# A change to a kernel

A Trainium2 kernel in Tile. Each change is traced through the code before it is run; then its result is given, and at the end why.

## The reference

~~~python
import numpy as np
import jax
import jax.numpy as jnp
def _softmax(x, axis=-1):
    return jax.nn.softmax(x, axis=axis)
def _gelu(x):
    return jax.nn.gelu(x, approximate=True)
def _silu(x):
    return jax.nn.silu(x)
def _sigmoid(x):
    return jax.nn.sigmoid(x)
def _layernorm(x, axis=-1, eps=1e-05):
    m = jnp.mean(x, axis=axis, keepdims=True)
    v = jnp.var(x, axis=axis, keepdims=True)
    return (x - m) / jnp.sqrt(v + eps)
def _scatter_add(tgt, idx, src, axis=0):
    return tgt.at[idx].add(src)
def _segment_sum(src, seg, n):
    return jax.ops.segment_sum(src, seg, n)
kernel_name = 'mk_prb_d1_jaxref_r4_58ec1c'
def setup_inputs(seed: int=0):
    np.random.seed(seed)
    _w = jnp.asarray
    def _L0_attn_setup():
        import jax, jax.numpy as jnp
        import numpy as np
        NUM_HEADS = 16
        D_MODEL = 256
        HEAD_DIM = D_MODEL // NUM_HEADS
        EPS = 1e-06
        def _feature_map(x):
            return jax.nn.elu(x) + 1.0
        key = jax.random.key(seed)
        ks = jax.random.split(key, 9)
        B, S, D = (4, 2048, D_MODEL)
        scale = 1.0 / np.sqrt(D)
        inputs_q = jax.random.normal(ks[0], (B, S, D), dtype=jnp.float32)
        Wq = jax.random.normal(ks[1], (D, D), dtype=jnp.float32) * scale
        Wk = jax.random.normal(ks[2], (D, D), dtype=jnp.float32) * scale
        Wv = jax.random.normal(ks[3], (D, D), dtype=jnp.float32) * scale
        Wo = jax.random.normal(ks[4], (D, D), dtype=jnp.float32) * scale
        bq = jnp.zeros((D,), jnp.float32)
        bk = jnp.zeros((D,), jnp.float32)
        bv = jnp.zeros((D,), jnp.float32)
        bo = jnp.zeros((D,), jnp.float32)
        return {'inputs_q': inputs_q, 'Wq': Wq, 'bq': bq, 'Wk': Wk, 'bk': bk, 'Wv': Wv, 'bv': bv, 'Wo': Wo, 'bo': bo}
    _L0_attn_in = _L0_attn_setup()
    def _L0_ffn_setup():
        import jax, jax.numpy as jnp
        import numpy as np
        MODEL_DIM = 256
        HIDDEN = 512
        NUM_GROUPS = 2
        EXPERTS_PER_GP = 4
        NUM_EXPERTS = NUM_GROUPS * EXPERTS_PER_GP
        TOP_K = 2
        B, T = (2, 512)
        def _swiglu(x):
            a, b = jnp.split(x, 2, axis=-1)
            return jax.nn.silu(a) * b
        key = jax.random.key(seed)
        ks = jax.random.split(key, 7)
        s = 0.02
        return {'x': jax.random.normal(ks[0], (B, T, MODEL_DIM), jnp.float32), 'w_in': jax.random.normal(ks[1], (HIDDEN * 2, MODEL_DIM), jnp.float32) * s, 'w_out': jax.random.normal(ks[2], (MODEL_DIM, HIDDEN), jnp.float32) * s, 'w1': jax.random.normal(ks[3], (HIDDEN * 2, MODEL_DIM), jnp.float32) * s, 'w2': jax.random.normal(ks[4], (NUM_EXPERTS, MODEL_DIM, HIDDEN), jnp.float32) * s, 'wg': jax.random.normal(ks[5], (NUM_GROUPS, MODEL_DIM), jnp.float32) * s, 'we': jax.random.normal(ks[6], (NUM_EXPERTS, MODEL_DIM), jnp.float32) * s, 'gb': jnp.zeros((NUM_GROUPS,), jnp.float32), 'eb': jnp.zeros((NUM_EXPERTS,), jnp.float32)}
    _L0_ffn_in = _L0_ffn_setup()
    _d = {'L0_attn_inputs_q': _L0_attn_in['inputs_q'], 'L0_attn_Wq': _L0_attn_in['Wq'], 'L0_attn_bq': _L0_attn_in['bq'], 'L0_attn_Wk': _L0_attn_in['Wk'], 'L0_attn_bk': _L0_attn_in['bk'], 'L0_attn_Wv': _L0_attn_in['Wv'], 'L0_attn_bv': _L0_attn_in['bv'], 'L0_attn_Wo': _L0_attn_in['Wo'], 'L0_attn_bo': _L0_attn_in['bo'], 'L0_ffn_w_in': _L0_ffn_in['w_in'], 'L0_ffn_w_out': _L0_ffn_in['w_out'], 'L0_ffn_w1': _L0_ffn_in['w1'], 'L0_ffn_w2': _L0_ffn_in['w2'], 'L0_ffn_wg': _L0_ffn_in['wg'], 'L0_ffn_we': _L0_ffn_in['we'], 'L0_ffn_gb': _L0_ffn_in['gb'], 'L0_ffn_eb': _L0_ffn_in['eb']}
    _x0 = _d['L0_attn_inputs_q']
    _d['L0_attn_inputs_q'] = jax.random.normal(jax.random.fold_in(jax.random.key(seed), 1), (16, 512, 256), dtype=_x0.dtype)
    del _x0
    return _d
def reference(L0_attn_inputs_q, L0_attn_Wq, L0_attn_bq, L0_attn_Wk, L0_attn_bk, L0_attn_Wv, L0_attn_bv, L0_attn_Wo, L0_attn_bo, L0_ffn_w_in, L0_ffn_w_out, L0_ffn_w1, L0_ffn_w2, L0_ffn_wg, L0_ffn_we, L0_ffn_gb, L0_ffn_eb):
    def _L0_attn_ref(inputs_q, Wq, bq, Wk, bk, Wv, bv, Wo, bo):
        import jax, jax.numpy as jnp
        import numpy as np
        NUM_HEADS = 16
        D_MODEL = 256
        HEAD_DIM = D_MODEL // NUM_HEADS
        EPS = 1e-06
        def _feature_map(x):
            return jax.nn.elu(x) + 1.0
        B, S, D = inputs_q.shape
        H, Dh = (NUM_HEADS, HEAD_DIM)
        q = (inputs_q @ Wq + bq).reshape(B, S, H, Dh)
        k = (inputs_q @ Wk + bk).reshape(B, S, H, Dh)
        v = (inputs_q @ Wv + bv).reshape(B, S, H, Dh)
        q = _feature_map(q)
        k = _feature_map(k)
        kv = jnp.einsum('bkhd,bkhm->bhdm', k, v)
        out = jnp.einsum('bqhd,bhdm->bqhm', q, kv)
        normalizer = jnp.einsum('bqhd,bkhd->bqh', q, k)
        normalizer = jnp.maximum(normalizer, EPS)
        out = out / normalizer[..., None]
        out = out.reshape(B, S, D)
        return out @ Wo + bo
    def _L0_ffn_ref(x, w_in, w_out, w1, w2, wg, we, gb, eb):
        import jax, jax.numpy as jnp
        import numpy as np
        MODEL_DIM = 256
        HIDDEN = 512
        NUM_GROUPS = 2
        EXPERTS_PER_GP = 4
        NUM_EXPERTS = NUM_GROUPS * EXPERTS_PER_GP
        TOP_K = 2
        B, T = (2, 512)
        def _swiglu(x):
            a, b = jnp.split(x, 2, axis=-1)
            return jax.nn.silu(a) * b
        Bs, Ts, C = x.shape
        S = Bs * Ts
        flat = x.reshape(S, C)
        shared = _swiglu(flat @ w_in.T) @ w_out.T
        g_probs = jax.nn.softmax(flat @ wg.T + gb, axis=-1)
        g_idx = jnp.argmax(g_probs, axis=-1)
        e_logits = flat @ we.T + eb
        egid = jnp.arange(NUM_EXPERTS) // EXPERTS_PER_GP
        masked = jnp.where(g_idx[:, None] == egid[None, :], e_logits, -jnp.inf)
        e_probs = jax.nn.softmax(masked, axis=-1)
        g_prob = jnp.take_along_axis(g_probs, g_idx[:, None], axis=1)
        p_expert = e_probs * g_prob
        topv, topi = jax.lax.top_k(p_expert, TOP_K)
        w_se = jnp.zeros((S, NUM_EXPERTS), x.dtype).at[jnp.arange(S)[:, None], topi].add(topv)
        h = _swiglu(flat @ w1.T)
        routed = jnp.zeros_like(shared)
        for e in range(NUM_EXPERTS):
            routed = routed + h * w_se[:, e:e + 1] @ w2[e].T
        return (shared + routed).reshape(Bs, Ts, C)
    x = L0_attn_inputs_q
    xn = _layernorm(x, axis=-1)
    x = x + _L0_attn_ref(xn, L0_attn_Wq, L0_attn_bq, L0_attn_Wk, L0_attn_bk, L0_attn_Wv, L0_attn_bv, L0_attn_Wo, L0_attn_bo) + _L0_ffn_ref(xn, L0_ffn_w_in, L0_ffn_w_out, L0_ffn_w1, L0_ffn_w2, L0_ffn_wg, L0_ffn_we, L0_ffn_gb, L0_ffn_eb)
    return x
_drawn_inputs = setup_inputs
def setup_inputs(seed=0):
    import zlib
    import numpy as np
    out = dict(_drawn_inputs(seed))
    spreads = {'L0_attn_bq': (0.0, 2.0),
     'L0_attn_bk': (0.0, 2.0),
     'L0_attn_bv': (0.0, 0.8),
     'L0_attn_bo': (0.0, 0.8),
     'L0_ffn_gb': (0.0, 0.8),
     'L0_ffn_eb': (0.0, 0.8)}
    factors = {'L0_attn_Wq': 55.32,
     'L0_attn_Wk': 28.52,
     'L0_ffn_w1': 8.0,
     'L0_ffn_w2': 8.0,
     'L0_ffn_wg': 8.0,
     'L0_ffn_we': 8.0,
     'L0_attn_Wv': 8.0,
     'L0_attn_Wo': 5.575,
     'L0_ffn_w_in': 8.0,
     'L0_ffn_w_out': 8.0}
    for name, (base, spread) in spreads.items():
        noise = np.random.default_rng([zlib.crc32(name.encode()), seed]).standard_normal(out[name].shape)
        drawn = base * np.exp(spread * noise) if base else spread * noise
        out[name] = jnp.asarray(drawn.astype(out[name].dtype))
    for name, factor in factors.items():
        out[name] = (out[name] * factor).astype(out[name].dtype)
    return out
~~~

## The kernel

This version passes the check below.

~~~python
from contextlib import ExitStack
import concourse.bass as bass
import concourse.tile as tile
from concourse import mybir
from concourse._compat import with_exitstack
from concourse.bass import ts
from concourse.masks import make_identity
FP = mybir.dt.float32
AF = mybir.ActivationFunctionType
ALU = mybir.AluOpType
AX = mybir.AxisListType
P = 128
LN_EPS = 1e-5
ATT_EPS = 1e-6
@with_exitstack
def block_kernel(
    ctx: ExitStack,
    tc: tile.TileContext,
    x: bass.AP,
    wq: bass.AP,
    wk: bass.AP,
    wv: bass.AP,
    wo: bass.AP,
    bq: bass.AP,
    bk: bass.AP,
    bv: bass.AP,
    bo: bass.AP,
    w_in: bass.AP,
    w1: bass.AP,
    w_out: bass.AP,
    w2: bass.AP,
    wg: bass.AP,
    we: bass.AP,
    gb: bass.AP,
    eb: bass.AP,
    out: bass.AP,
):
    nc = tc.nc
    B, S, D = x.shape
    G = wg.shape[1]
    E = we.shape[1]
    EG = E // G
    HID = w_out.shape[0]
    DH = 16
    KD = D // P
    KH = HID // P
    NT = S // P
    assert G == 2 and EG == 4 and D == 256 and S == 512
    PAIRS = [(g * EG + i, g * EG + i + d) for g in range(G) for d in range(1, EG) for i in range(EG - d)]
    NP = len(PAIRS)
    GP = NP // G
    TT = B * NT
    TILES = TT + NP - 1
    LINE = [0, 1, 2, 3, 0, 2, 1, 3]
    SPOT = [0, 1, 2, 4, 6, 3]
    NL = len(LINE)
    BASE = D + 2
    ROW = HID + BASE
    TG = 8
    TR = 5
    assert TT % TG == 0
    const = ctx.enter_context(tc.tile_pool(name="const", bufs=1))
    wp = ctx.enter_context(tc.tile_pool(name="weights", bufs=1))
    xp = ctx.enter_context(tc.tile_pool(name="x", bufs=2))
    keep = ctx.enter_context(tc.tile_pool(name="keep", bufs=1))
    work = ctx.enter_context(tc.tile_pool(name="work", bufs=2))
    one = ctx.enter_context(tc.tile_pool(name="one", bufs=1))
    small = ctx.enter_context(tc.tile_pool(name="small", bufs=2))
    dram = ctx.enter_context(tc.tile_pool(name="dram", bufs=1, space=bass.MemoryType.DRAM))
    ps_mm = ctx.enter_context(tc.tile_pool(name="ps_mm", bufs=5, space=bass.MemoryType.PSUM))
    ps_y = ctx.enter_context(tc.tile_pool(name="ps_y", bufs=2, space=bass.MemoryType.PSUM))
    ps_o = ctx.enter_context(tc.tile_pool(name="ps_o", bufs=1, space=bass.MemoryType.PSUM))
    h_d = dram.tile([TT * P, ROW], FP, name="h_d")
    out_rows = out.rearrange("b s d -> (b s) d")
    def load_x(b, pieces=1):
        xt = xp.tile([P, NT, D], FP, tag="x", name=f"x_{b}")
        n = NT // pieces
        for i in range(pieces):
            nc.sync.dma_start(
                out=xt[:, ts(i, n), :], in_=x[b, ts(i, n * P), :].rearrange("(t p) d -> p t d", p=P)
            )
        return xt
    eps_sb = const.tile([P, 1], FP)
    nc.gpsimd.memset(eps_sb, LN_EPS)
    ident = const.tile([P, P], FP)
    make_identity(nc, ident)
    xs = {0: load_x(0, NT)}
    KR = D + E + G
    wkr_sb = wp.tile([P, KD, KR], FP)
    nc.sync.dma_start(out=wkr_sb[:, :, 0:D], in_=wk.rearrange("(c p) f -> p c f", p=P))
    nc.gpsimd.dma_start(out=wkr_sb[:, :, D : D + E], in_=we.rearrange("(c p) e -> p c e", p=P))
    nc.gpsimd.dma_start(out=wkr_sb[:, :, D + E : KR], in_=wg.rearrange("(c p) e -> p c e", p=P))
    wq_sb = wp.tile([P, KD, D], FP)
    nc.sync.dma_start(out=wq_sb, in_=wq.rearrange("(c p) f -> p c f", p=P))
    bkr_sb = const.tile([P, KR], FP)
    nc.gpsimd.dma_start(out=bkr_sb[:, 0:D], in_=bk.partition_broadcast(P))
    nc.gpsimd.dma_start(out=bkr_sb[:, D : D + E], in_=eb.partition_broadcast(P))
    nc.gpsimd.dma_start(out=bkr_sb[:, D + E : KR], in_=gb.partition_broadcast(P))
    bq_sb = const.tile([P, D], FP)
    nc.gpsimd.dma_start(out=bq_sb, in_=bq.partition_broadcast(P))
    bv_sb = const.tile([P, KD], FP)
    nc.gpsimd.dma_start(out=bv_sb, in_=bv.rearrange("(c p) -> p c", p=P))
    bo_sb = const.tile([P, D], FP)
    nc.gpsimd.dma_start(out=bo_sb, in_=bo.partition_broadcast(P))
    if B > 1:
        xs[1] = load_x(1)
    w1_sb = wp.tile([P, KD, 2 * HID], FP)
    nc.sync.dma_start(out=w1_sb, in_=w1.rearrange("(c p) f -> p c f", p=P))
    win_sb = wp.tile([P, KD, 2 * HID], FP)
    nc.sync.dma_start(out=win_sb, in_=w_in.rearrange("(c p) f -> p c f", p=P))
    wv_sb = wp.tile([P, KD, D], FP)
    nc.sync.dma_start(out=wv_sb, in_=wv.rearrange("(c p) f -> p c f", p=P))
    wo_sb = wp.tile([P, KD, D], FP)
    nc.sync.dma_start(out=wo_sb, in_=wo.rearrange("(c p) d -> p c d", p=P))
    wout_sb = wp.tile([P, KH, D], FP)
    nc.sync.dma_start(out=wout_sb, in_=w_out.rearrange("(c p) d -> p c d", p=P))
    w2_sb = wp.tile([P, KH, G * NL * D], FP)
    def load_expert(i):
        return nc.sync.dma_start(
            out=w2_sb[:, :, ts(i, D)],
            in_=w2[:, i // NL * EG + LINE[i % NL], :].rearrange("(c p) d -> p c d", p=P),
        )
    ones = const.tile([P, P], FP)
    nc.gpsimd.memset(ones, 1.0)
    headmask = const.tile([P, P], FP)
    nc.gpsimd.affine_select(
        out=headmask, in_=ones, pattern=[[-DH, P // DH], [0, DH]],
        compare_op=ALU.is_ge, fill=0.0, base=0, channel_multiplier=1,
    )
    nc.gpsimd.affine_select(
        out=headmask, in_=headmask, pattern=[[DH, P // DH], [0, DH]],
        compare_op=ALU.is_ge, fill=0.0, base=DH - 1, channel_multiplier=-1,
    )
    before = const.tile([P, P], FP)
    nc.gpsimd.affine_select(
        out=before, in_=ones, pattern=[[1, P]],
        compare_op=ALU.is_gt, fill=0.0, base=0, channel_multiplier=-1,
    )
    place = const.tile([P, NT * G, EG], FP)
    for j in range(EG):
        nc.gpsimd.memset(place[:, :, j : j + 1], float(j))
    BF = mybir.dt.bfloat16
    count = const.tile([P, P], BF)
    nc.gpsimd.iota(count, pattern=[[1, P]], base=0, channel_multiplier=0,
                   allow_small_or_imprecise_dtypes=True)
    number = const.tile([P, TT], BF)
    nc.gpsimd.iota(number, pattern=[[1, TT]], base=1, channel_multiplier=0,
                   allow_small_or_imprecise_dtypes=True)
    row = const.tile([P, 1], FP)
    nc.gpsimd.iota(row, pattern=[[0, 1]], base=0, channel_multiplier=1,
                   allow_small_or_imprecise_dtypes=True)
    first_slot = const.tile([P, TR], FP)
    nc.gpsimd.iota(first_slot, pattern=[[P, TR]], base=0, channel_multiplier=TR * P,
                   allow_small_or_imprecise_dtypes=True)
    steps = const.tile([P, NP], FP)
    spots = [(g * NL + i) * D for g in range(G) for i in SPOT]
    for c in range(NP):
        nc.gpsimd.memset(steps[:, c : c + 1], float(spots[c] - (spots[c - 1] if c else 0)))
    hot = keep.tile([P, TT, NP], BF)
    ahead_of = keep.tile([P, TT + 1, NP], BF)
    nc.gpsimd.memset(ahead_of[:, 0, :], 0.0)
    def normalize(b):
        xt = xs.pop(b)
        st = small.tile([P, NT, 6], FP, tag="st", name=f"st_{b}")
        mv = small.tile([P, NT, 2], FP, tag="mv", name=f"mv_{b}")
        for t in range(NT):
            nc.vector.bn_stats(out=st[:, t, :], in_=xt[:, t, :])
        for t in range(NT):
            nc.vector.bn_aggr(out=mv[:, t, :], in_=st[:, t, :])
        sd = small.tile([P, NT], FP, tag="sd", name=f"sd_{b}")
        nc.scalar.activation(sd, mv[:, :, 1], AF.Sqrt, bias=eps_sb)
        rs = small.tile([P, NT], FP, tag="rs", name=f"rs_{b}")
        nc.vector.reciprocal(rs, sd)
        xn = work.tile([P, NT, D], FP, tag="xn", name=f"xn_{b}")
        for t in range(NT):
            nc.vector.tensor_scalar(
                xn[:, t, :], xt[:, t, :], mv[:, t, 0:1], rs[:, t : t + 1], ALU.subtract, ALU.mult
            )
        res = work.tile([P, NT, BASE], FP, tag="res", name=f"res_{b}")
        nc.gpsimd.tensor_tensor(
            res[:, :, 0:D], xt, bo_sb.unsqueeze(1).to_broadcast([P, NT, D]), ALU.add
        )
        xnT = work.tile([P, KD, S], FP, tag="xnT", name=f"xnT_{b}")
        for c in range(KD):
            pt = ps_mm.tile([P, S], FP, tag="mm", name=f"pt_{b}_{c}")
            for t in range(NT):
                nc.tensor.transpose(pt[:, ts(t, P)], xn[:, t, ts(c, P)], ident)
            nc.scalar.copy(xnT[:, c, :], pt)
        return res, xn, xnT
    def feature_map(b, y, tag):
        low = one.tile([P, NT, D], FP, tag="low", name=f"{tag}_{b}")
        nc.vector.tensor_scalar(low, y, 0.0, None, ALU.min)
        nc.scalar.activation(low, low, AF.Exp)
        nc.vector.scalar_tensor_tensor(y, y, 0.0, low, ALU.max, ALU.add)
    def project(b, xnT):
        kk = work.tile([P, NT, D], FP, tag="kk", name=f"kk_{b}")
        qq = work.tile([P, NT, D], FP, tag="qq", name=f"qq_{b}")
        lg = small.tile([P, NT, E + G], FP, tag="lg", name=f"lg_{b}")
        for t in range(NT):
            pk = ps_mm.tile([P, KR], FP, tag="mm", name=f"pk_{b}_{t}")
            for k in range(KD):
                nc.tensor.matmul(
                    pk, lhsT=xnT[:, k, ts(t, P)], rhs=wkr_sb[:, k, :],
                    start=(k == 0), stop=(k == KD - 1),
                )
            nc.vector.tensor_tensor(kk[:, t, :], pk[:, 0:D], bkr_sb[:, 0:D], ALU.add)
            nc.vector.tensor_tensor(lg[:, t, :], pk[:, D:KR], bkr_sb[:, D:KR], ALU.add)
        feature_map(b, kk, "km")
        for t2 in range(0, NT, 2):
            pq = ps_mm.tile([P, 2, D], FP, tag="mm", name=f"pq_{b}_{t2}")
            for t in (0, 1):
                for k in range(KD):
                    nc.tensor.matmul(
                        pq[:, t, :], lhsT=xnT[:, k, ts(t2 + t, P)], rhs=wq_sb[:, k, :],
                        start=(k == 0), stop=(k == KD - 1),
                    )
            nc.vector.tensor_tensor(
                qq[:, t2 : t2 + 2, :], pq, bq_sb.unsqueeze(1).to_broadcast([P, 2, D]), ALU.add
            )
        feature_map(b, qq, "qm")
        return qq, kk, lg
    def route(b, lg, res):
        def tl(n, tag):
            return small.tile([P, NT, n], FP, tag=tag, name=f"{tag}_{b}")
        def grouped(a):
            return a.rearrange("p t (g e) -> p t g e", g=G)
        def spread(a):
            return a.unsqueeze(3).to_broadcast([P, NT, G, EG])
        mx = tl(G + 1, "mx")
        nc.vector.tensor_reduce(mx[:, :, 0:G], grouped(lg[:, :, 0:E]), AX.X, ALU.max)
        nc.vector.tensor_reduce(mx[:, :, G : G + 1], lg[:, :, E : E + G], AX.X, ALU.max)
        ex = tl(E + G, "ex")
        nc.vector.tensor_tensor(
            grouped(ex[:, :, 0:E]), grouped(lg[:, :, 0:E]), spread(mx[:, :, 0:G]), ALU.subtract
        )
        nc.vector.tensor_tensor(
            ex[:, :, E : E + G], lg[:, :, E : E + G],
            mx[:, :, G : G + 1].to_broadcast([P, NT, G]), ALU.subtract,
        )
        nc.scalar.activation(ex, ex, AF.Exp)
        sm = tl(G + 1, "sm")
        nc.vector.tensor_reduce(sm[:, :, 0:G], grouped(ex[:, :, 0:E]), AX.X, ALU.add)
        nc.vector.tensor_reduce(sm[:, :, G : G + 1], ex[:, :, E : E + G], AX.X, ALU.add)
        nc.vector.reciprocal(sm, sm)
        gm = tl(G, "gm")
        e0, e1 = ex[:, :, E : E + 1], ex[:, :, E + 1 : E + 2]
        nc.vector.tensor_tensor(gm[:, :, 0:1], e0, e1, ALU.is_ge)
        nc.vector.tensor_tensor(gm[:, :, 1:2], e0, e1, ALU.is_lt)
        pe = tl(E, "pe")
        nc.vector.tensor_tensor(
            grouped(pe), grouped(ex[:, :, 0:E]), spread(sm[:, :, 0:G]), ALU.mult
        )
        pf = pe.rearrange("p t (g e) -> p (t g) e", g=G)
        wins = small.tile([P, NT * G, EG], FP, tag="wins", name=f"wins_{b}")
        beats = small.tile([P, NT * G, EG - 1], FP, tag="beats", name=f"beats_{b}")
        nc.gpsimd.tensor_copy(wins, place)
        for s in range(1, EG):
            n = EG - s
            nc.vector.tensor_tensor(beats[:, :, 0:n], pf[:, :, 0:n], pf[:, :, s:EG], ALU.is_ge)
            nc.vector.tensor_tensor(wins[:, :, 0:n], wins[:, :, 0:n], beats[:, :, 0:n], ALU.add)
            nc.vector.tensor_tensor(
                wins[:, :, s:EG], wins[:, :, s:EG], beats[:, :, 0:n], ALU.subtract
            )
        sel = small.tile([P, NT * G, EG], FP, tag="sel", name=f"sel_{b}")
        nc.vector.scalar_tensor_tensor(
            sel, wins, EG - 2.5, gm.rearrange("p t g -> p (t g)").unsqueeze(2).to_broadcast([P, NT * G, EG]),
            ALU.is_ge, ALU.mult,
        )
        nc.vector.tensor_tensor(
            pe, pe, sm[:, :, G : G + 1].to_broadcast([P, NT, E]), ALU.mult
        )
        mine = hot[:, ts(b, NT), :]
        marks = mine.rearrange("p t (g c) -> p (t g) c", g=G)
        parts = small.tile([P, 2, NT * G, GP], FP, tag="parts", name=f"parts_{b}")
        c = 0
        for d in range(1, EG):
            n = EG - d
            nc.vector.tensor_tensor(
                marks[:, :, c : c + n], sel[:, :, 0:n], sel[:, :, d:EG], ALU.mult
            )
            i, j = (0, 1) if d < EG - 1 else (1, 0)
            nc.vector.tensor_tensor(
                parts[:, i, :, c : c + n], marks[:, :, c : c + n], pf[:, :, 0:n], ALU.mult
            )
            nc.vector.tensor_tensor(
                parts[:, j, :, c : c + n], marks[:, :, c : c + n], pf[:, :, d:EG], ALU.mult
            )
            c += n
        for i in range(2):
            nc.vector.tensor_reduce(
                res[:, :, D + i : D + i + 1],
                parts[:, i].rearrange("p (t g) c -> p t (g c)", g=G), AX.X, ALU.add,
            )
        for t in range(b * NT, (b + 1) * NT):
            nc.gpsimd.tensor_tensor(ahead_of[:, t + 1, :], ahead_of[:, t, :], hot[:, t, :], ALU.add)
    def hidden_rows(b, xnT):
        for t in range(NT):
            halves = []
            for half in range(2):
                ph = ps_mm.tile([P, HID], FP, tag="mm", name=f"phr_{b}_{t}_{half}")
                for k in range(KD):
                    nc.tensor.matmul(
                        ph, lhsT=xnT[:, k, ts(t, P)], rhs=w1_sb[:, k, ts(half, HID)],
                        start=(k == 0), stop=(k == KD - 1),
                    )
                halves.append(ph)
            sa = work.tile([P, HID], FP, tag="sa", name=f"sa_hr_{b}_{t}")
            nc.scalar.activation(sa, halves[0], AF.Silu)
            hr = work.tile([P, HID], FP, tag="hr", name=f"hr_{b}_{t}", bufs=3)
            nc.vector.tensor_tensor(hr, halves[1], sa, ALU.mult)
            nc.sync.dma_start(out=h_d[ts(b * NT + t, P), 0:HID], in_=hr)
    def hidden(b, xnT):
        h = one.tile([P, KH, S], FP, tag="hs", name=f"hs_{b}")
        for f in range(KH):
            halves = []
            for half in range(2):
                ph = ps_mm.tile([P, S], FP, tag="mm", name=f"phs_{b}_{f}_{half}")
                for k in range(KD):
                    nc.tensor.matmul(
                        ph, lhsT=win_sb[:, k, ts(half * KH + f, P)], rhs=xnT[:, k, :],
                        start=(k == 0), stop=(k == KD - 1),
                    )
                halves.append(ph)
            sa = work.tile([P, S], FP, tag="sa", name=f"sa_hs_{b}_{f}")
            nc.scalar.activation(sa, halves[0], AF.Silu)
            nc.vector.tensor_tensor(h[:, f, :], halves[1], sa, ALU.mult)
        return h
    def summarize(b, xn, kk):
        k2 = one.tile([P, 2, D], FP, tag="k2", name=f"k2_{b}")
        nc.gpsimd.tensor_tensor(k2, kk[:, 0:2, :], kk[:, 2:4, :], ALU.add)
        nc.gpsimd.tensor_tensor(k2[:, 0, :], k2[:, 0, :], k2[:, 1, :], ALU.add)
        pxk = ps_mm.tile([P, KD, D], FP, tag="mm", name=f"pxk_{b}")
        for c in range(KD):
            for t in range(NT):
                nc.tensor.matmul(
                    pxk[:, c, :], lhsT=xn[:, t, ts(c, P)], rhs=kk[:, t, :],
                    start=(t == 0), stop=(t == NT - 1),
                )
        xk = one.tile([P, KD, D], FP, tag="xk", name=f"xk_{b}")
        nc.scalar.copy(xk, pxk)
        pks = ps_mm.tile([P, D], FP, tag="mm", name=f"pks_{b}")
        nc.tensor.matmul(pks, lhsT=ones, rhs=k2[:, 0, :], start=True, stop=True)
        ksb = one.tile([P, D], FP, tag="ksb", name=f"ksb_{b}")
        nc.vector.tensor_copy(ksb, pks)
        return xk, ksb
    def mix(b, xk, ksb):
        pvk = ps_mm.tile([P, KD, P], FP, tag="mm", name=f"pvk_{b}")
        for c in range(KD):
            for k in range(KD):
                nc.tensor.matmul(
                    pvk[:, c, :], lhsT=wv_sb[:, k, ts(c, P)], rhs=xk[:, k, ts(c, P)],
                    start=(k == 0), stop=(k == KD - 1),
                )
        vk = one.tile([P, KD, P], FP, tag="vk", name=f"vk_{b}")
        for c in range(KD):
            nc.vector.scalar_tensor_tensor(
                vk[:, c, :], ksb[:, ts(c, P)], bv_sb[:, c : c + 1], pvk[:, c, :], ALU.mult, ALU.add
            )
        nc.vector.tensor_tensor(
            vk, vk, headmask.unsqueeze(1).to_broadcast([P, KD, P]), ALU.mult
        )
        pm = ps_mm.tile([P, KD, D], FP, tag="mm", name=f"pm_{b}")
        for c in range(KD):
            nc.tensor.matmul(
                pm[:, c, :], lhsT=vk[:, c, :], rhs=wo_sb[:, c, :], start=True, stop=True
            )
        kvo = one.tile([P, KD, D], FP, tag="kvo", name=f"kvo_{b}")
        nc.scalar.copy(kvo, pm)
        return kvo
    def attend(b, qq, ksb):
        H = D // DH
        qk = one.tile([P, NT, D], FP, tag="low", name=f"qk_{b}")
        nc.vector.tensor_tensor(qk, qq, ksb.unsqueeze(1).to_broadcast([P, NT, D]), ALU.mult)
        rz = small.tile([P, NT * H], FP, tag="rz", name=f"rz_{b}")
        nc.vector.tensor_reduce(
            rz, qk.rearrange("p t (h e) -> p (t h) e", e=DH), AX.X, ALU.add
        )
        nc.vector.tensor_scalar(rz, rz, ATT_EPS, None, ALU.max)
        nc.vector.reciprocal(rz, rz)
        nc.vector.tensor_tensor(
            qq.rearrange("p t (h e) -> p (t h) e", e=DH),
            qq.rearrange("p t (h e) -> p (t h) e", e=DH),
            rz.unsqueeze(2).to_broadcast([P, NT * H, DH]), ALU.mult,
        )
        qT = one.tile([P, KD, S], FP, tag="qT", name=f"qT_{b}")
        for c in range(KD):
            pt = ps_mm.tile([P, S], FP, tag="mm", name=f"pqt_{b}_{c}")
            for t in range(NT):
                nc.tensor.transpose(pt[:, ts(t, P)], qq[:, t, ts(c, P)], ident)
            nc.scalar.copy(qT[:, c, :], pt)
        return qT
    def gather(b, res, qT, kvo, hs):
        for t in range(NT):
            po = ps_o.tile([P, D], FP, tag="po", name=f"po_{b}_{t}")
            parts = [(hs[:, f, ts(t, P)], wout_sb[:, f, :]) for f in range(KH)]
            parts += [(qT[:, c, ts(t, P)], kvo[:, c, :]) for c in range(KD)]
            for i, (a, w) in enumerate(parts):
                nc.tensor.matmul(po, lhsT=a, rhs=w, start=(i == 0), stop=(i == len(parts) - 1))
            nc.vector.tensor_tensor(res[:, t, 0:D], po, res[:, t, 0:D], ALU.add)
        nc.sync.dma_start(
            out=h_d[ts(b, S), HID:ROW].rearrange("(t p) h -> p t h", p=P), in_=res
        )
    def order():
        I32, U32 = mybir.dt.int32, mybir.dt.uint32
        total = keep.tile([P, NP], FP)
        nc.vector.tensor_copy(total, ahead_of[:, TT, :])
        pc = ps_mm.tile([P, 2 * NP], FP, tag="mm", name="pc")
        nc.tensor.matmul(pc[:, 0:NP], lhsT=before, rhs=total, start=True, stop=True)
        nc.tensor.matmul(pc[:, NP:], lhsT=ones, rhs=total, start=True, stop=True)
        pcs = keep.tile([P, 2 * NP], FP)
        nc.vector.tensor_copy(pcs, pc)
        ci = keep.tile([P, NP], I32)
        nc.vector.tensor_scalar(ci, pcs[:, NP:], float(P - 1), None, ALU.add)
        nc.vector.tensor_scalar(ci, ci, 7, 7, ALU.arith_shift_right, ALU.logical_shift_left)
        PAD = 8
        runs = [keep.tile([P, PAD + NP], FP, name=f"runs_{i}") for i in range(2)]
        for r in runs:
            nc.gpsimd.memset(r, 0.0)
        nc.vector.tensor_copy(runs[0][:, PAD:], ci)
        for i, d in enumerate((1, 2, 4, 8)):
            a, r = runs[i % 2], runs[(i + 1) % 2]
            nc.vector.tensor_tensor(r[:, PAD:], a[:, PAD:], a[:, PAD - d : PAD - d + NP], ALU.add)
        starts = runs[0][:, PAD - 1 : PAD - 1 + NP]
        off = keep.tile([P, NP], FP)
        nc.vector.tensor_tensor(off, pcs[:, 0:NP], starts, ALU.add)
        sl = one.tile([P, TT, NP], FP, tag="low", name="sl")
        nc.vector.tensor_tensor(
            sl, ahead_of[:, 0:TT, :], off.unsqueeze(1).to_broadcast([P, TT, NP]), ALU.add
        )
        nc.vector.tensor_tensor(sl, sl, hot, ALU.mult)
        slot = keep.tile([P, TT], I32)
        slf = keep.tile([P, TT], FP)
        nc.vector.tensor_reduce(slf, sl, AX.X, ALU.add)
        nc.vector.tensor_copy(slot, slf)
        part = keep.tile([P, 2, TT], I32)
        nc.vector.tensor_scalar(part[:, 0, :], slot, P - 1, None, ALU.bitwise_and)
        nc.vector.tensor_scalar(part[:, 1, :], slot, 7, None, ALU.arith_shift_right)
        place_of = keep.tile([P, 2, TT], BF)
        nc.vector.tensor_copy(place_of, part)
        at = keep.tile([P, TR, NP], FP)
        nc.vector.tensor_tensor(
            at, starts.unsqueeze(1).to_broadcast([P, TR, NP]),
            first_slot.unsqueeze(2).to_broadcast([P, TR, NP]), ALU.is_le,
        )
        nc.vector.tensor_tensor(
            at, steps.unsqueeze(1).to_broadcast([P, TR, NP]), at, ALU.mult
        )
        of = keep.tile([P, TR], FP)
        nc.vector.tensor_reduce(of, at, AX.X, ALU.add)
        where = keep.tile([P, TR], I32)
        nc.vector.tensor_copy(where, of)
        pi = ps_y.tile([P, 2 * TILES], FP, tag="py", name="pi")
        for g in range(TT // TG):
            row_of, tile_of = (place_of[:, i, ts(g, TG)].unsqueeze(2) for i in range(2))
            lo = work.tile([P, TG, P], BF, tag="lo", name=f"lo_{g}")
            nc.vector.tensor_tensor(
                lo, count.unsqueeze(1).to_broadcast([P, TG, P]), row_of.to_broadcast([P, TG, P]),
                ALU.is_equal,
            )
            at_tile = one.tile([P, TG, TILES], BF, tag="at_tile", name=f"at_tile_{g}")
            nc.vector.tensor_tensor(
                at_tile, count[:, 0:TILES].unsqueeze(1).to_broadcast([P, TG, TILES]),
                tile_of.to_broadcast([P, TG, TILES]), ALU.is_equal,
            )
            hi = work.tile([P, TG, 2, TILES], BF, tag="hi", name=f"hi_{g}")
            nc.vector.tensor_tensor(
                hi[:, :, 0, :], at_tile,
                number[:, ts(g, TG)].unsqueeze(2).to_broadcast([P, TG, TILES]), ALU.mult,
            )
            nc.vector.tensor_scalar(hi[:, :, 1, :], at_tile, row, None, ALU.mult)
            for t in range(TG):
                nc.tensor.matmul(
                    pi, lhsT=lo[:, t, :], rhs=hi[:, t].rearrange("p i n -> p (i n)"),
                    start=(g + t == 0), stop=(g * TG + t == TT - 1),
                )
        pis = keep.tile([P, 2, TILES], FP)
        nc.vector.tensor_copy(pis.rearrange("p i n -> p (i n)"), pi)
        free = keep.tile([P, TILES], FP)
        nc.vector.tensor_scalar(free, pis[:, 0, :], 0.0, float(2 * TT * P), ALU.is_equal, ALU.mult)
        tok = keep.tile([P, TILES], FP)
        nc.vector.scalar_tensor_tensor(
            tok, pis[:, 0, :], float(P), pis[:, 1, :], ALU.mult, ALU.add
        )
        source = keep.tile([P, TILES], U32)
        nc.vector.tensor_scalar(source, tok, float(-P), 0.0, ALU.add, ALU.max)
        goal = keep.tile([P, TILES], U32)
        nc.vector.scalar_tensor_tensor(goal, tok, float(-P), free, ALU.add, ALU.add)
        return source, goal, where
    regs = []
    def experts(i, source, goal, where):
        hg = work.tile([P, ROW], FP, tag=("kk", "qq", "xn")[i % 3], name=f"hg_{i}")
        nc.gpsimd.indirect_dma_start(
            out=hg, out_offset=None, in_=h_d,
            in_offset=bass.IndirectOffsetOnAxis(ap=source[:, i : i + 1], axis=0),
        )
        pt = ps_mm.tile([P, KH, P], FP, tag="mm", name=f"pht_{i}")
        for f in range(KH):
            nc.tensor.transpose(pt[:, f, :], hg[:, ts(f, P)], ident)
        hT = work.tile([P, KH, P], FP, tag="hr", name=f"hT_{i}", bufs=3)
        nc.scalar.copy(hT, pt)
        py = ps_y.tile([P, 2, D], FP, tag="py", name=f"py_{i}")
        if i % TR == 0:
            _, regs[:] = nc.values_load_multi_w_load_instructions(
                where[i // TR : i // TR + 1, :], engines=[mybir.EngineType.PE],
                min_val=0, max_val=(G * NL - 2) * D,
                skip_runtime_bounds_check_because="a sum of steps up to one of the pairs, whatever the counts",
            )
        for f in range(KH):
            nc.tensor.matmul(
                py.rearrange("p j d -> p (j d)"), lhsT=hT[:, f, :],
                rhs=w2_sb[:, f, bass.ds(regs[i % TR], 2 * D)],
                start=(f == 0), stop=(f == KH - 1),
            )
        y = work.tile([P, D], FP, tag="y", name=f"y_{i}", bufs=4)
        nc.vector.scalar_tensor_tensor(
            y, py[:, 0, :], hg[:, ROW - 2 : ROW - 1], hg[:, HID : HID + D], ALU.mult, ALU.add
        )
        nc.vector.scalar_tensor_tensor(
            y, py[:, 1, :], hg[:, ROW - 1 : ROW], y, ALU.mult, ALU.add
        )
        nc.gpsimd.indirect_dma_start(
            out=out_rows, out_offset=bass.IndirectOffsetOnAxis(ap=goal[:, i : i + 1], axis=0),
            in_=y, in_offset=None, bounds_check=TT * P - 1, oob_is_err=False,
        )
    def front(b, res, xn, xnT):
        qq, kk, lg = project(b, xnT)
        route(b, lg, res)
        return qq, kk
    waiting = list(range(G * NL))
    here = normalize(0)
    ready = front(0, *here)
    for b in range(B):
        (res, xn, xnT), (qq, kk) = here, ready
        if b + 2 < B:
            xs[b + 2] = load_x(b + 2)
        if b + 1 < B:
            here = normalize(b + 1)
            ready = front(b + 1, *here)
        else:
            lists = order()
        hidden_rows(b, xnT)
        xk, ksb = summarize(b, xn, kk)
        hs = hidden(b, xnT)
        kvo = mix(b, xk, ksb)
        qT = attend(b, qq, ksb)
        gather(b, res, qT, kvo, hs)
        for e in waiting[: 2 if b + 1 < B else G * NL]:
            tc.keep_in_program_order(load_expert(e))
        waiting = waiting[2:]
    for i in range(TILES):
        experts(i, *lists)
def kernel(**inputs):
    import numpy as np
    import concourse.bacc as bacc
    from concourse.bass_utils import run_bass_kernel_spmd
    attn = {k[len("L0_attn_"):]: np.asarray(v) for k, v in inputs.items() if k.startswith("L0_attn_")}
    ffn = {k[len("L0_ffn_"):]: np.asarray(v) for k, v in inputs.items() if k.startswith("L0_ffn_")}
    x = attn["inputs_q"]
    given = {
        "x": x,
        "wq": attn["Wq"], "wk": attn["Wk"], "wv": attn["Wv"], "wo": attn["Wo"],
        "bq": attn["bq"], "bk": attn["bk"], "bv": attn["bv"], "bo": attn["bo"],
        "w_in": ffn["w_in"].T, "w1": ffn["w1"].T, "w_out": ffn["w_out"].T,
        "w2": ffn["w2"].transpose(2, 0, 1),
        "wg": ffn["wg"].T, "we": ffn["we"].T, "gb": ffn["gb"], "eb": ffn["eb"],
    }
    nc = bacc.Bacc("TRN2", target_bir_lowering=False, num_devices=1)
    arrays, aps = {}, {}
    for name, a in given.items():
        a = np.ascontiguousarray(a)
        arrays[f"in_{name}"] = a
        aps[name] = nc.dram_tensor(
            f"in_{name}", a.shape, mybir.dt.from_np(a.dtype), kind="ExternalInput"
        ).ap()
    aps["out"] = nc.dram_tensor("out_0", x.shape, mybir.dt.from_np(x.dtype), kind="ExternalOutput").ap()
    with tile.TileContext(nc) as tc:
        block_kernel(tc, **aps)
    r = run_bass_kernel_spmd(nc, [arrays], core_ids=[0])
    return r.results[0]["out_0"]
~~~

## The check

Each version is built for the chip and then run in the instruction-level simulator with its race detector on. The run must end, and the outputs must be finite and agree with the reference within bounds. A version can fail by a data race, a semaphore race, a deadlock, NaN or inf, wrong values, a read of memory that it has not written, or a refusal by the build. The simulator fills memory that was never written with NaN and refuses most reads of bytes that still belong to an earlier tile. Tile gives a tile its slot at its first write; tiles of one tag take their slots in the order in which the code first writes them, while other ready work may be reordered; a deadlock over slots is found when the kernel is built. The race detector takes semaphore waits and drains, with what follows from them, as order. Queue order serves between TensorE's matmuls and transposes, except in the row-tile case below; on another engine it does not order a compute instruction's write after an earlier compute instruction's read, whatever the distance. It also counts as data races, when nothing orders them, two engines on one PSUM bank and 32-partition quadrant, reads included; two matmuls from different row tiles of one tiling mode into one bank and quadrant; and two Pool instructions in which different Q7 cores both read or both write the same 16 partitions, the cores being counted from each operand's start partition. A wait on an engine's compute instruction covers its earlier compute instructions. Most reads of SBUF or PSUM bytes last written under another tensor's name are refused, padding included.

## Change 1, to the kernel above

~~~diff
--- before.py
+++ after.py
@@ -1,3 +1,4 @@
+import itertools
 from contextlib import ExitStack
 import concourse.bass as bass
 import concourse.tile as tile
@@ -56,6 +57,7 @@
     NL = len(LINE)
     BASE = D + 2
     ROW = HID + BASE
+    AHEAD = 2
     TG = 8
     TR = 5
     assert TT % TG == 0
@@ -397,9 +399,7 @@
             for i, (a, w) in enumerate(parts):
                 nc.tensor.matmul(po, lhsT=a, rhs=w, start=(i == 0), stop=(i == len(parts) - 1))
             nc.vector.tensor_tensor(res[:, t, 0:D], po, res[:, t, 0:D], ALU.add)
-        nc.sync.dma_start(
-            out=h_d[ts(b, S), HID:ROW].rearrange("(t p) h -> p t h", p=P), in_=res
-        )
+            nc.sync.dma_start(out=h_d[ts(b * NT + t, P), HID:ROW], in_=res[:, t, :])
     def order():
         I32, U32 = mybir.dt.int32, mybir.dt.uint32
         total = keep.tile([P, NP], FP)
@@ -487,15 +487,19 @@
         nc.vector.scalar_tensor_tensor(goal, tok, float(-P), free, ALU.add, ALU.add)
         return source, goal, where
     regs = []
-    def experts(i, source, goal, where):
-        hg = work.tile([P, ROW], FP, tag=("kk", "qq", "xn")[i % 3], name=f"hg_{i}")
+    buffers = itertools.cycle(("kk", "qq", "xn"))
+    def fetch(i, source, name):
+        hg = work.tile([P, ROW], FP, tag=next(buffers), name=f"{name}_{i}")
         nc.gpsimd.indirect_dma_start(
             out=hg, out_offset=None, in_=h_d,
             in_offset=bass.IndirectOffsetOnAxis(ap=source[:, i : i + 1], axis=0),
         )
+        return hg
+    def experts(i, source, goal, where, ahead=None):
+        hg = fetch(i, source, "hg")
         pt = ps_mm.tile([P, KH, P], FP, tag="mm", name=f"pht_{i}")
         for f in range(KH):
-            nc.tensor.transpose(pt[:, f, :], hg[:, ts(f, P)], ident)
+            nc.tensor.transpose(pt[:, f, :], (hg if ahead is None else ahead)[:, ts(f, P)], ident)
         hT = work.tile([P, KH, P], FP, tag="hr", name=f"hT_{i}", bufs=3)
         nc.scalar.copy(hT, pt)
         py = ps_y.tile([P, 2, D], FP, tag="py", name=f"py_{i}")
@@ -537,18 +541,23 @@
             here = normalize(b + 1)
             ready = front(b + 1, *here)
         else:
+            nc.sync.dma_start(
+                out=h_d[ts(b, S), HID:ROW].rearrange("(t p) h -> p t h", p=P), in_=res
+            )
             lists = order()
         hidden_rows(b, xnT)
         xk, ksb = summarize(b, xn, kk)
         hs = hidden(b, xnT)
         kvo = mix(b, xk, ksb)
         qT = attend(b, qq, ksb)
+        if b + 1 == B:
+            ahead = [fetch(i, lists[0], "ha") for i in range(AHEAD)]
         gather(b, res, qT, kvo, hs)
         for e in waiting[: 2 if b + 1 < B else G * NL]:
             tc.keep_in_program_order(load_expert(e))
         waiting = waiting[2:]
     for i in range(TILES):
-        experts(i, *lists)
+        experts(i, *lists, ahead[i] if i < AHEAD else None)
 def kernel(**inputs):
     import numpy as np
     import concourse.bacc as bacc
~~~

### Trace

1. The diff, hunk by hunk.
 - `import itertools` and `AHEAD = 2`: names only.
 - `gather`: the single store of `res` to `h_d[ts(b, S), HID:ROW]` becomes one store per `t`, on the sync queue.
 - `fetch`: new helper with an iterator over the tags "kk", "qq", "xn"; it gathers rows of `h_d` into a `[P, ROW]` tile.
 - `experts`: new argument `ahead`; the transposes read `ahead` when it is given, otherwise `hg`.
 - Main loop, last trip: an early store of `res` to `h_d`, placed before `order()`; two `fetch` calls between `attend` and `gather`; `experts` receives `ahead[i]` for i < 2.

2. Per-tile store in `gather`. Here B=16, NT=4, S=512, D=256, HID=512, BASE=258, ROW=770. The old view put token (t, p) at row b*512 + t*128 + p. The new store writes `h_d[ts(b * NT + t, P), HID:ROW]`, starting at row (4b+t)*128, which is the same row. For b=0, t=0 that is rows 0..127; for b=7, t=2, rows 3840..3967; for b=15, t=3, rows 8064..8191. Source `res[:, t, :]` is [128, 258] and the target is [128, 258]. Each store follows the `res[:, t, 0:D]` add for its own t. Columns D and D+1 come from `route`, which ran in `front(b)`. Together the four stores cover exactly what the old one did.

3. Does the early store read anything unwritten? At b=15, `res` is res_15, from `normalize(15)` at trip 14. Columns 0:256 are written by `nc.gpsimd.tensor_tensor(res[:, :, 0:D], ...)`. Columns 256 and 257 are written by the two `tensor_reduce` calls into `res[:, :, D + i : D + i + 1]`. `front(15)` also ran at trip 14, so all 258 columns have a writer earlier in the code. The shapes agree, [128, 4, 258] on both sides, and this is the view the old store used.

4. Does the early store collide with the add in `gather(15)`? It reads `res`, and VectorE then writes `res[:, t, 0:D]`. Both name the same tile, so this is a write after a read between a DMA and VectorE on a tracked tile, and Tile puts a wait there. The same holds for the early store and the four later stores into rows 7680..8191, columns 512:770: a write after write on the tile `h_d`. The Trainium skill states that two DMAs through one engine are not ordered without the completion semaphore, so queue order would not suffice; the generated wait from tile tracking supplies the order.

5. Are all the bytes that `fetch` reads ahead written? The indirect DMA names `in_=h_d` whole and pulls 770 columns per row. Columns 0:512 for batches 0..15 come from `hidden_rows`, and `hidden_rows(15)` stands earlier in trip 15. Columns 512:770 for batches 0..14 come from `gather(0..14)`; for batch 15 they come from the early store. Unused positions have tok = 0, and `source` takes max(-128, 0) = 0, a written row. So every byte has a writer under the name `h_d`, and the read depends on all of them as a read of the whole tile.

6. Does the value of those last columns matter? For batch 15, columns 512:768 hold x + bo without attention and the shared part at that point. In `experts`, `ahead` feeds only `(hg if ahead is None else ahead)[:, ts(f, P)]` with f=0..3, columns 0:512. The residual `hg[:, HID : HID + D]` and the weights `hg[:, ROW - 2 : ROW - 1]` and `hg[:, ROW - 1 : ROW]` come from `hg`, fetched again after `gather(15)`. Columns 0:512 do not change after `hidden_rows(15)`. The same `source[:, i : i + 1]` drives both fetches, so the rows match. The stale columns never reach a result.

7. Write after read on DRAM: ha_0 and ha_1 read `h_d`, then `gather(15)` stores into it from the sync queue. The issuing engines differ, and nothing in the DMA engines orders them. Both accesses are on the tile `h_d`, with the gather naming the whole of it, so every later store overlaps it in the access history and waits for both gathers. The later hg_0 fetch again depends on the four stores.

8. Slots, two per tag. kk: kk_14 and kk_15 hold them; ha_0 takes kk_14's, last read in `summarize(14)`. qq: ha_1 takes qq_14's, last read by the transposes of `attend(14)`. The cycle continues with hg_0 in xn (xn_14's slot), hg_1 in kk (kk_15's, free after `summarize(15)`), hg_2 in qq (qq_15's, free after `attend(15)`), and hg_3 in xn (xn_15's). hg_4 in kk needs ha_0's slot, free once `experts(0)` transposes. hg_5 in qq needs ha_1's, free after `experts(1)`. hg_6 in xn needs hg_0's, free after the y additions of trip 0. A middle trip such as hg_40 waits on hg_34, and the last, hg_74 (TILES = 64+12-1 = 75), on hg_68. Each release lies in earlier code.

9. Does the wait of `gather(15)` on ha_0 and ha_1 close a ring? Those gathers need `order()`, the stores of `hidden_rows(15)`, and released slots of batch 14. None of these needs `gather(15)`. `order` uses tag "low" before `qk_15`, as its place in the code gives. On Pool, the indirect DMAs come after the `k2` adds of `summarize(15)` in code; neither depends on the fetches. No ring appears.

10. Space and legality. hg and ha take 770*4 = 3080 bytes in slots sized by 4*256*4 = 4096; no new tag exists. The transpose operand is `[128, 128]` fp32 from SBUF, as with hg. PSUM tags and matmul order are untouched. `load_expert`: 16 entries at two a trip are used up after trip 7, so trip 15 issues none. `ahead` is assigned at trip 15 before its use, and `lists[0]` is `source`.

11. Weighing: no fault was found. The riskiest new access is the early read of `h_d` against batch 15's residual columns. It is filled by the early store of `res`, ordered by the tracking of the tile `h_d`, and made harmless by the y additions taking `hg[:, HID : HID + D]` from the second fetch. A residual doubt is how finely the DRAM tile's write-after-read is tracked. The version is expected to pass.

Verdict before the run: it passes the check (chance of passing: 91 in 100).

### Result

The version passed the check. It also gave the right result on a Trainium2 chip.

## Why change 1 passed

A near version produced NaN or inf:

~~~text
NonfiniteError: h_d_87 has 2322 nan elements, 2.3559253246753245% of the runs that the gather moves
~~~

From that version to this one:

~~~diff
--- before.py
+++ after.py
@@ -542,4 +542,7 @@
             ready = front(b + 1, *here)
         else:
+            nc.sync.dma_start(
+                out=h_d[ts(b, S), HID:ROW].rearrange("(t p) h -> p t h", p=P), in_=res
+            )
             lists = order()
         hidden_rows(b, xnT)
~~~

The riskiest place is the early `fetch(i, lists[0], "ha")`. It gathers whole rows of `h_d`, 770 columns, before `gather(15)` has stored columns 512 to 769 of rows 7680 to 8191. The line that keeps it right is the added store before `order()`, `out=h_d[ts(b, S), HID:ROW].rearrange("(t p) h -> p t h", p=P), in_=res`, which gives those bytes a writer; columns 0 to 511 come from `hidden_rows(15)`.

The near version differs only by that store. Its message counts 2322 NaN elements: 2322 / 258 = 9 rows, and 2322 / (128 × 770) = 2.356 %, the printed percentage. So one gather met 9 rows of batch 15 with all 258 trailing columns unwritten. Which of the two early fetches it was is not named; likely `ha_0`.

The early values of columns 512 to 767 are provisional, x plus `bo_sb`. They reach nothing: `ahead` feeds only `ts(f, P)`, columns 0 to 511, while the residual and weights come from `hg`, gathered again after `gather(15)`. By the code the near version's NaN would also stay out of the output; its run on a chip is not shown.

The deciding rule is the check's: memory never written is NaN, and every element that a gather moves counts.

The trace in hindsight. The forecast was right. Step 5 decided it: it gave columns 512:770 of batch 15 to the early store, the line whose absence makes the near version's NaN. Step 6 closed the other half, that the provisional residual is never used. Steps 4 and 7 rest on Tile tracking the DRAM tile `h_d`, which no printed line shows; the pass finds no race there, and step 11's doubt about that tracking is settled for this schedule. The slot chain of steps 8 and 9 is settled by the build.

To carry over. When a gather of whole rows is moved ahead of the store of some columns, check that every column it moves has an earlier writer, used or not, and that the provisional columns reach no result.
